# A change to a kernel

A Trainium2 kernel in raw Bass. Each change is traced through the code before it is run; then its result is given, and at the end why.

## The inputs

From the reference program:

~~~python
kernel_name = 'mk_xattn_ffn_d1_seqx_r4_87dd29'
~~~

The reference program's inputs, by name, type and shape:

~~~text
x: float32 [4, 512, 512]
ctx_1024: float32 [4, 512, 256]
L0_xattn_in_proj_w: float32 [512, 256]
L0_xattn_conv_w: float32 [512, 4]
L0_xattn_conv_b: float32 [512]
L0_xattn_x_proj_w: float32 [48, 512]
L0_xattn_dt_proj_w: float32 [512, 16]
L0_xattn_dt_proj_b: float32 [512]
L0_xattn_A_log: float32 [512, 16]
L0_xattn_D: float32 [512]
L0_ffn_w_gate: float32 [2048, 512]
L0_ffn_w_up: float32 [2048, 512]
L0_ffn_w_down: float32 [512, 2048]
L0_ffn_ln_weight: float32 [2048]
~~~

## The kernel

This version passes the check below. Parts that the changes do not touch are left out, as marked.

~~~python
from contextlib import ExitStack
import concourse.bass as bass
from concourse import mybir
F32 = mybir.dt.float32
BF16 = mybir.dt.bfloat16
ALU = mybir.AluOpType
ACT = mybir.ActivationFunctionType
AX = mybir.AxisListType
P = 128
NB, L, E = 4, 512, 512
DM, DS, DR, TAPS = 256, 16, 16, 4
KE = E // P
KL = L // P
KM = DM // P
INNER = 2048
KI = INNER // P
NJ = INNER // 512
TILES = NB * KL
B_AT, C_AT, XD = 32, 48, 64
LN_EPS, Q_EPS, RMS_EPS = 1e-5, 1e-5, 1e-6
EARLY = 3
RING = 4
DIAG = (1, 4, 6, 11, 13, 15)
MAGIC = 1.5 * 2.0 ** 23
WELEMS = float(INNER * E)
class Steps:
    def __init__(self, eng, sem):
        self.eng, self.sem, self.n = eng, sem, 0
    def done(self, ins):
        ins.then_inc(self.sem, 1)
        self.n += 1
    def wait(self):
        self.eng.wait_ge(self.sem, self.n)
def tile(n):
    return 0 <= n < TILES
def mixer_ffn(nc, x, ctx_t, in_t, conv_w, conv_b, xp_t, dt_t, dt_b, a_log, d_skip, w_all, ln_w, out):
    es = ExitStack()
    with es:
        def sb(name, shape, dt=F32):
            return es.enter_context(nc.sbuf_tensor(name, shape, dt))
        def sem(name):
            return es.enter_context(nc.semaphore(name))
        arena = sb("arena", [P, 203 * 256])
        def part(at, kib):
            return arena[:, at * 256:(at + kib) * 256]
# ... lines 46 to 48 left out
        def gate_rows(b):
            return x_all[:, b * KL:(b + 1) * KL, :]
# ... lines 51 to 57 left out
        W_AT = ((128, 136, 144, 152), (64, 72, 80, 88), (96, 104, 96, 104))
        WD_AT = (32, 40, 48, 56)
        def w_full(at):
            return part(at, 8)
        def w_cut(at):
            return part(at, 8).bitcast(BF16).rearrange("p (h a n) -> p h a n", h=2, a=2)[:, :, 0, :]
        def halves(ap):
            return ap.rearrange("p (h n) -> p h n", h=2)
# ... lines 66 to 75 left out
        def wd(c):
            return w_cut(WD_AT[c // 4])[:, c % 4 // 2, c % 2 * 512:c % 2 * 512 + 512]
# ... lines 78 to 114 left out
        ps = es.enter_context(nc.psum_tensor("ps", [P, 8, 512], F32))
        G_BANK, U_BANK, DOWN_BANK = (4, 6, 0), (5, 7, 1), (2, 3)
        ps_q = ps[:, 6:8, :].rearrange("p a n -> p (a n)").bitcast(BF16).rearrange("p (k n) -> p k n", k=KI)
        def ps_end(half):
            return ps[:, half, :].bitcast(BF16).rearrange("p (k n) -> p k n", k=KI // 2)
        c_dram = nc.dram_tensor("c_rows", [NB, DS, L], F32).ap()
        wq_dram = nc.dram_tensor("w_ternary", [8, P, INNER], BF16).ap()
        names = """consts_loaded proj_loaded conv_loaded in_loaded started consts_set act_consts dve_consts
# ... lines 123 to 125 left out
            w_staged wd_scaled wd_cut a_ready dA_ready dB_ready dBu_ready scan_done p_ready p_added y_done y_gated
            lnw_loaded wg_loaded wu_loaded var_ready rstd_ready bias_ready xn_ready s1_ready x_rounded q1_ready p_last
            g_psum u_psum sg_ready h_ready ssq_ready p2_ready aq_ready tq_ready q_ready
            identb_ready qT_psum qT_copied qT_end ssq_end_ready fin_end down_psum down_scaled fin_done dve_steps act_steps pool_steps""".split()
        S = {n: sem(n) for n in names}
# ... lines 131 to 140 left out
        LAST = NB * DS - 1
        ACT_SUMMED, DVE_SUMMED = (4, 5, 5), (0, 3, 7)
        DVE_CUT, ACT_CUT = ((0, 1), (0, 2), (1, 0)), ((0, 0), (0, 3), (1, 1), (1, 2), (1, 3))
        FFN_STEPS = range(TILES)
        END = TILES - 1
        def hold(eng, *waits):
            for name, v in zip(waits[0::2], waits[1::2]):
                if v > 0:
                    eng.wait_ge(S[name] if isinstance(name, str) else name, v)
        UNIT_USERS = (("conv", 0, 0), ("conv", 0, 1), ("conv", 1, 0), ("conv", 1, 1), ("conv", 2, 0), ("conv", 2, 1),
# ... lines 151 to 154 left out
        def two(kind, b, h):
            at = UNIT_USERS.index((kind, b, h)) % 3 * 2
            return ps[:, at:at + 2, :]
        def unit_read(kind, b, h):
            n = b * 2 + h + 1
            return {"conv": ("conv_steps", n * 6), "dt": ("delta_ready", delta_count(b, h)), "z": ("szT_ready", n),
                    "du": ("duT_ready", n)}[kind]
        def delta_count(b, h):
            return b // 2 * 4 + h * 2 + b % 2 + 1
        def is_diag(k):
            return k % DS in DIAG
        def slot(k):
            return len([j for j in range(k) if is_diag(j) == is_diag(k)]) % 2
        def slot_free(k):
            same = [j for j in range(k) if is_diag(j) == is_diag(k)]
            return same[-2] * KE + KE if len(same) > 1 else 0
        def xn(t):
            return xn_early[:, t, :] if t < EARLY else xn_late[:, t % 2, :]
        def q1(t):
            return (q1_early if t < EARLY else q1_late)[:, t % EARLY, :]
        def added(k, half):
            if k % DS == DS - 1 and half == 1:
                return "y_done", (k // DS + 1) * KL
            return "p_added", k * 2 + half + 1 - k // DS
        def flat(ap):
            return ap.rearrange("p k l -> p (k l)")
        block = es.enter_context(nc.Block())
        @block.sync
        def _(sp):
            def load(dst, src, s):
                sp.dma_start(dst, src).then_inc(S[s], 16)
            ctx_v = ctx_t.rearrange("(k p) n -> p k n", p=P)
            x_v = x.rearrange("b (k p) n -> p b k n", p=P)
            def load_x(b):
                sp.dma_start(gate_rows(b), x_v[:, b, :, :]).then_inc(x_loaded[b], 16)
            def load_ctx(b):
                sp.dma_start(ctx[:, :, b * L:b * L + L], ctx_v[:, :, b * L:b * L + L]).then_inc(ctx_loaded[b], 16)
            load_ctx(0)
            load(in_s, in_t.rearrange("(k p) n -> p k n", p=P), "in_loaded")
            load(cw[:], conv_w.rearrange("(k p) n -> p k n", p=P), "conv_loaded")
            with nc.allow_non_contiguous_dma("one column for each channel"):
                load(cb[:], conv_b.rearrange("(k p) -> p k", p=P), "conv_loaded")
            load_x(0)
            def load_weight(w, k):
                sp.dma_start(w_full(W_AT[w][k]), w_all[w * 4 + k, :, :]).then_inc(w_loaded[w][k], 16)
            def store_weight(w, k):
                if (w, k) in ACT_CUT:
                    sp.wait_ge(S["w_staged_act"], ACT_CUT.index((w, k)) + 1)
                else:
                    sp.wait_ge(S["w_staged"], DVE_CUT.index((w, k)) + 1)
                sp.dma_start(halves(wq_dram[w * 4 + k, :, :]), w_cut(W_AT[w][k])).then_inc(wq_stored[w][k], 16)
            def store_c(g):
                sp.wait_ge(S["xdbl_ready"], g + 1)
                for j in range(2):
                    sp.dma_start(c_dram[2 * g + j, :, :], xdbl[j * XD + C_AT:j * XD + XD, g, :]
                                 ).then_inc(S["c_stored"], 16)
            load_weight(0, 0)
            load_ctx(1)
            load_weight(0, 1)
            load_weight(0, 2)
            load_ctx(2)
            load_weight(0, 3)
            load_x(1)
            load_ctx(3)
            load_weight(1, 0)
            load_weight(1, 1)
            load_x(2)
            load_weight(1, 2)
            load_weight(1, 3)
            load_x(3)
            load(a_neg[:], a_log.rearrange("(k p) n -> p k n", p=P), "consts_loaded")
            with nc.allow_non_contiguous_dma("one column for each channel"):
                load(dsk[:], d_skip.rearrange("(k p) -> p k", p=P), "consts_loaded")
            store_weight(0, 0)
            store_weight(0, 1)
            sp.wait_ge(S["in_proj_done"], NB * 2)
            load_weight(2, 0)
            load_weight(2, 1)
            store_weight(0, 2)
            store_c(0)
            store_c(1)
            store_weight(0, 3)
            sp.wait_ge(S["w_summed"], 4)
            load_weight(2, 2)
            store_weight(1, 0)
            sp.wait_ge(S["w_summed"], 5)
            load_weight(2, 3)
            store_weight(1, 1)
            store_weight(1, 2)
            store_weight(1, 3)
            sp.wait_ge(S["c_stored"], 16 * NB)
            def load_c(k):
                s, n = k % 2, k // 2
                hold(sp, "p_ready", k - 1)
                sp.dma_start(c_bc[:, s, :], c_dram[k // DS, k % DS, :].partition_broadcast(P)
                             ).then_inc(c_loaded[s], 16)
            load_c(0)
            load_c(1)
            def load_ternary(dst, w, k, s):
                sp.wait_ge(wq_stored[w][k], 16)
                load(dst[:, k, :], wq_dram[w * 4 + k, :, :], s)
            def load_down(k):
                sp.dma_start(w_full(WD_AT[k]), w_all[8 + k, :, :]).then_inc(wd_loaded[k], 16)
            def turn_q1(t):
                sp.wait_ge(S["q1_ready"], t + 1)
                sp.dma_start(q1T[:, t, :, :], q1(t), transpose=True).then_inc(q1T_done[t], 16)
            def turn_q(t):
                sp.wait_ge(S["q_ready"], t + 1)
                hold(sp, "down_psum", t - 1)
                sp.dma_start(q2T[:, t % 2, :, :], q2[:, t % 2, :], transpose=True).then_inc(qT_done[t % 2], 16)
            out_v = out.rearrange("b (k p) n -> p (b k) n", p=P)
            for b in range(NB):
                for n in range(DS):
                    if b * DS + n > 1:
                        load_c(b * DS + n)
                    if n >= 4 and n % 2 == 0 and n < 12 and b > 0:
                        k = n // 2 - 2
                        sp.wait_ge(S["y_gated"], b * KL)
                        if b == 1:
                            load_ternary(wg, 0, k, "wg_loaded")
                        if b == 2:
                            load_ternary(wu, 1, k, "wu_loaded")
                        if b == 3 and k < 2:
                            load_down(k)
                        if b == 3 and k == 2:
                            load(lnw, ln_w.partition_broadcast(P), "lnw_loaded")
                    if b == 3 and n == 12:
                        hold(sp, *added(b * DS + 8, 0))
                        load_down(3)
                    if b == 3 and n in (9, 13):
                        turn_q1(n // 4 - 2)
            sp.wait_ge(S["dA_ready"], NB * DS * KE)
            load_down(2)
            def store_out(t):
                if t == END:
                    sp.wait_ge(S["fin_end"], 1)
                else:
                    sp.wait_ge(S["fin_done"], t + 1)
                sp.dma_start(out_v[:, t, :], o_s[:, t % 2, :]).then_inc(out_stored[t % 2], 16)
            turn_q1(2)
            for t in range(TILES + 3):
                if tile(t - 3):
                    store_out(t - 3)
                if tile(t - 1) and t - 1 < END - 1:
                    turn_q(t - 1)
                if tile(t + 2) and t + 2 >= EARLY:
                    turn_q1(t + 2)
            for s in range(2):
                sp.wait_ge(out_stored[s], 16 * (TILES // 2))
        @block.gpsimd
        def _(pool):
            own = Steps(pool, S["pool_steps"])
            own.done(nc.gpsimd.memset(ident[:], 0.0))
            own.wait()
            nc.gpsimd.affine_select(out=ident[:], in_=ident[:], compare_op=ALU.not_equal, fill=1.0, base=0,
                                    pattern=[[-1, P]], channel_multiplier=1).then_inc(S["consts_set"], 1)
            nc.gpsimd.memset(mhalf[:], -0.5).then_inc(S["consts_set"], 1)
            own.done(nc.gpsimd.memset(row16[:], 0.0))
            own.wait()
            own.done(nc.gpsimd.affine_select(out=row16[:], in_=row16[:], compare_op=ALU.not_equal, fill=1.0, base=-DR,
                                             pattern=[[0, 1]], channel_multiplier=1))
            own.wait()
            nc.gpsimd.affine_select(out=row16[:], in_=row16[:], compare_op=ALU.not_equal, fill=1.0, base=-XD - DR,
                                    pattern=[[0, 1]], channel_multiplier=1).then_inc(S["consts_set"], 1)
            def load(dst, src, s):
                nc.gpsimd.dma_start(dst, src).then_inc(S[s], 16)
            xp_v = xp_t.rearrange("(k p) n -> p k n", p=P)
            pool.wait_ge(S["started"], 1)
            load(xp_s[:, :, 0:DR], xp_v[:, :, 0:DR], "proj_loaded")
            load(xp_s[:, :, B_AT:XD], xp_v[:, :, DR:DR + 2 * DS], "proj_loaded")
            for at in (0, XD):
                load(dt_s[at:at + DR, :], dt_t, "proj_loaded")
                load(dt_s[at + DR:at + DR + 1, :], dt_b.rearrange("(a n) -> a n", a=1), "proj_loaded")
            def x_power(b):
                pool.wait_ge(S["x_var"], b + 1)
                nc.gpsimd.tensor_tensor(rstd_x[:, b, :], var_x[:, b, :], mhalf[:, 0:KE],
                                        ALU.pow).then_inc(S["x_rstd"], 1)
                pool.wait_ge(S["x_rstd"], b + 1)
            def x_norm(b):
                for k in range(KE):
                    row = x_all[:, b * KE + k, :]
                    nc.gpsimd.tensor_scalar(row, row, mv_x[:, b, k, 0:1], rstd_x[:, b, k:k + 1], ALU.subtract,
                                            ALU.mult).then_inc(S["x_normed"], 1)
            def du(b):
                pool.wait_ge(S["delta_ready"], delta_count(b, 1))
                if b < 2:
                    pool.wait_ge(wq_stored[0][b], 16)
                else:
                    pool.wait_ge(S["duT_psum"], (b - 2) * 2 + 2)
                nc.gpsimd.tensor_tensor(du_s[:, b % 2, :, :], delta_u[:, b, 0, :, :], delta_u[:, b, 1, :, :],
                                        ALU.mult).then_inc(S["du_ready"], 1)
            for b in range(3):
                x_power(b)
                x_norm(b)
            du(0)
            du(1)
            x_power(3)
            x_norm(3)
            du(2)
            du(3)
            pool.wait_ge(S["consts_loaded"], 16 * 2)
            for k in range(KE):
                nc.gpsimd.tensor_scalar(skip[:, k, :], ident[:], dsk[:, k:k + 1], None,
                                        ALU.mult).then_inc(S["skip_ready"], 1)
            def product(k):
                s = k % 2
                pool.wait_ge(c_loaded[s], (k // 2 + 1) * 16)
                pool.wait_ge(S["scan_done"], k * KE + KE)
                nc.gpsimd.tensor_tensor(hs[:, k % RING, :, :], hs[:, k % RING, :, :],
                                        c_bc[:, s:s + 1, :].to_broadcast([P, KE, L]),
                                        ALU.mult).then_inc(S["p_ready"], 1)
            x_v = x.rearrange("b (k p) n -> p b k n", p=P)
            def add_x(b):
                pool.wait_ge(S["y_gated"], (b + 1) * KL)
                nc.gpsimd.dma_start(gate_rows(b), x_v[:, b, :, :], accum_op=ALU.add).then_inc(x1_added[b], 16)
            def power(n, first, last):
                hold(pool, "var_ready", n)
                nc.gpsimd.tensor_tensor(rstd2[:, first:last], var2[:, first:last], mhalf[:, first:last],
                                        ALU.pow).then_inc(S["rstd_ready"], 1)
            for b in range(NB):
                for n in range(DS):
                    if b * DS + n < LAST:
                        product(b * DS + n)
                    if n == 3 and b > 0:
                        add_x(b - 1)
                    if b == NB - 1 and n % 4 == 0 and n // 4 < EARLY:
                        power(n // 4 + 1, 0, 1)
                    if b == NB - 1 and n in (6, 10):
                        t = n // 4 - 1
                        pool.wait_ge(S["x_rounded"], t + 1)
                        nc.gpsimd.tensor_scalar(q1(t), xn(t), MAGIC, 127.0, ALU.subtract,
                                                ALU.min).then_inc(S["q1_ready"], 1)
            add_x(NB - 1)
            def weigh(t, s, half):
                hold(pool, "h_ready", t * 4 + 2 * half + 2, "q_ready", t - 1)
                w = slice(half * 1024, half * 1024 + 1024)
                nc.gpsimd.tensor_tensor(p2[:, s, w], h2[:, s, w], lnw[:, w], ALU.mult).then_inc(S["p2_ready"], 1)
            def weigh_end(j):
                hold(pool, "h_ready", END * 4 + j + 1, "q_ready", END - 1)
                w = slice(j * 512, j * 512 + 512)
                nc.gpsimd.tensor_tensor(p2[:, END % 2, w], h2[:, END % 2, w], lnw[:, w],
                                        ALU.mult).then_inc(S["p2_ready"], 1)
            def add_rows(t):
                pool.wait_ge(S["down_scaled"], t + 1)
                nc.gpsimd.tensor_tensor(o_s[:, t % 2, :], o_s[:, t % 2, :], x_all[:, t, :],
                                        ALU.add).then_inc(S["fin_done"], 1)
            pool.wait_ge(S["lnw_loaded"], 16)
            for t in FFN_STEPS:
                if tile(t - 1) or tile(t + 3):
                    power(EARLY + t + 1, 0 if tile(t + 3) else 1, 2 if tile(t - 1) else 1)
                if t < END:
                    weigh(t, t % 2, 0)
                    weigh(t, t % 2, 1)
                    if tile(t - 2):
                        add_rows(t - 2)
            for j in range(NJ):
                weigh_end(j)
            power(EARLY + END + 2, 1, 2)
            add_rows(END - 2)
            add_rows(END - 1)
        @block.scalar
        def _(act):
            own = Steps(act, S["act_steps"])
            act.wait_ge(S["conv_loaded"], 16 * 2)
            def last_tap(b, h):
                act.wait_ge(S["in_proj_done"], b * 2 + h + 1)
                for j in range(2):
                    k = 2 * h + j
                    nc.scalar.activation(delta_u[:, b, 1, k, :], two("conv", b, h)[:, j, :], ACT.Identity,
                                         bias=cb[:, k:k + 1],
                                         scale=cw[:, k, TAPS - 1:TAPS]).then_inc(S["tap0_done"], 1)
            def silu_u(b):
                act.wait_ge(S["conv_steps"], (b + 1) * 12)
                u = flat(delta_u[:, b, 1])
                nc.scalar.activation(u, u, ACT.Silu).then_inc(S["u_ready"], 1)
            def silu_z(b, h):
                act.wait_ge(S["szT_psum"], b * 2 + 2)
                nc.scalar.activation(gate_rows(b)[:, 2 * h:2 * h + 2, :], two("z", b, h),
                                     ACT.Silu).then_inc(S["szT_ready"], 1)
            def sum_weight(w, k):
                act.wait_ge(w_loaded[w][k], 16)
                own.done(nc.scalar.activation(w_junk, w_full(W_AT[w][k]), ACT.Abs,
                                              accum_out=wstat[:, w * 4 + k:w * 4 + k + 1]))
                own.wait()
                act.sem_inc(S["w_summed_act"], 1)
            def scale_weight(w, k):
                act.wait_ge(S["w_inv_ready"], w + 1)
                nc.scalar.activation(w_full(W_AT[w][k]), w_full(W_AT[w][k]), ACT.Identity, bias=magic[:],
                                     scale=winv[:, w:w + 1]).then_inc(S["w_scaled"], 1)
            def cut_weight(w, k):
                act.wait_ge(S["w_scaled"], w * 4 + k + 1)
                nc.scalar.activation(w_cut(W_AT[w][k]), halves(w_full(W_AT[w][k])), ACT.Sign,
                                     bias=minus_magic[:]).then_inc(S["w_staged_act"], 1)
            def keep_xdbl(g):
                act.wait_ge(S["xdbl_psum"], g + 1)
                nc.scalar.activation(xdbl[:, g, :], ps[:, 6, :], ACT.Identity,
                                     bias=row16[:]).then_inc(S["xdbl_ready"], 1)
            def keep_bT(g):
                act.wait_ge(S["bT_psum"], g + 1)
                nc.scalar.activation(bT[:, 2 * g:2 * g + 2, :, :], ps[:, 7, :].rearrange(
                    "p (k j n) -> p j k n", k=KL, j=2)[:, :, :, B_AT:C_AT], ACT.Copy).then_inc(S["bT_ready"], 1)
            def softplus(b, h):
                act.wait_ge(S["v_psum"], delta_count(b, h))
                nc.scalar.activation(delta_u[:, b, 0, 2 * h:2 * h + 2, :], two("dt", b, h),
                                     ACT.Softplus).then_inc(S["delta_ready"], 1)
            act.preload_act_table_set("silu_and_others")
            last_tap(0, 0)
            sum_weight(0, 0)
            last_tap(0, 1)
            sum_weight(0, 1)
            last_tap(1, 0)
            sum_weight(0, 2)
            last_tap(1, 1)
            sum_weight(0, 3)
            last_tap(2, 0)
            silu_u(0)
            act.wait_ge(S["dve_consts"], 2)
            scale_weight(0, 0)
            silu_u(1)
            last_tap(2, 1)
            last_tap(3, 0)
            cut_weight(0, 0)
            scale_weight(0, 1)
            sum_weight(1, 2)
            scale_weight(0, 2)
            last_tap(3, 1)
            act.wait_ge(S["consts_set"], 3)
            keep_xdbl(0)
            silu_u(2)
            scale_weight(0, 3)
            silu_u(3)
            cut_weight(0, 3)
            act.preload_act_table_set("softplus")
            softplus(0, 0)
            softplus(1, 0)
            keep_xdbl(1)
            softplus(0, 1)
            softplus(1, 1)
            keep_bT(0)
            softplus(2, 0)
            softplus(3, 0)
            softplus(2, 1)
            scale_weight(1, 0)
            softplus(3, 1)
            keep_bT(1)
            act.preload_act_table_set("silu_and_others")
            silu_z(0, 0)
            silu_z(0, 1)
            scale_weight(1, 1)
            scale_weight(1, 2)
            silu_z(1, 0)
            cut_weight(1, 1)
            silu_z(1, 1)
# ... lines 508 to 520 left out
            def norm(t):
                hold(act, "bias_ready", t + 1, "q1_ready", t - 1 if t > EARLY + 1 else 0)
                nc.scalar.activation(xn(t), x_all[:, t, :], ACT.Identity, bias=bia[:],
                                     scale=rstd2[:, 0:1]).then_inc(S["xn_ready"], 1)
            for b in range(NB):
                for n in range(DS):
# ... lines 527 to 538 left out
                    for i in range(KE):
                        hold(act, "scan_done", (k - 2) * KE + i + 1)
                        nc.scalar.activation(dA[:, s, i, :], delta_u[:, b, 0, i, :], ACT.Exp,
                                             scale=a_neg[:, i, n:n + 1]).then_inc(S["dA_ready"], 1)
                    if b == NB - 1 and n >= 4 and n % 4 == 0:
                        norm(n // 4 - 1)
                    if b == NB - 1 and n >= 6 and n % 4 == 2:
                        t = n // 4 - 1
                        act.wait_ge(S["s1_ready"], t + 1)
                        nc.scalar.activation(xn(t), xn(t), ACT.Identity, bias=magic[:],
                                             scale=s1[:]).then_inc(S["x_rounded"], 1)
            act.preload_act_table_set("silu_and_others")
            act.wait_ge(S["w_inv_ready"], 3)
            DOWN_ORDER = (0, 1, 3, 2)
            def scale_down(n):
                k = DOWN_ORDER[n]
                act.wait_ge(wd_loaded[k], 16)
                nc.scalar.activation(w_full(WD_AT[k]), w_full(WD_AT[k]), ACT.Identity, bias=magic[:],
                                     scale=winv[:, 2:3]).then_inc(S["wd_scaled"], 1)
            def cut_down(n):
                k = DOWN_ORDER[n]
                act.wait_ge(S["wd_scaled"], n + 1)
                nc.scalar.activation(w_cut(WD_AT[k]), halves(w_full(WD_AT[k])), ACT.Sign,
                                     bias=minus_magic[:]).then_inc(S["wd_cut"], 1)
            def round_x(t):
                act.wait_ge(S["s1_ready"], t + 1)
                nc.scalar.activation(xn(t), xn(t), ACT.Identity, bias=magic[:], scale=s1[:]).then_inc(S["x_rounded"], 1)
            for n in range(2):
                scale_down(n)
                cut_down(n)
            scale_down(2)
            def scale_rows(t):
                hold(act, "down_psum", t + 1, out_stored[t % 2], t // 2 * 16)
                nc.scalar.activation(o_s[:, t % 2, :], ps[:, DOWN_BANK[t % 2], :], ACT.Copy,
                                     scale=dsc[:, t:t + 1]).then_inc(S["down_scaled"], 1)
            def silu(t, j):
                i = t * 4 + j
                hold(act, "g_psum", i + 1, "h_ready", i - 1)
                nc.scalar.activation(sg[:, j % 2, :], ps[:, G_BANK[i % 3], :], ACT.Silu,
                                     scale=scales[:, t, 0:1]).then_inc(S["sg_ready"], 1)
            for t in FFN_STEPS:
# ... lines 580 to 600 left out
                if tile(t - 1):
                    hold(act, "aq_ready", t)
                    nc.scalar.activation(p2[:, 1 - s, :], p2[:, 1 - s, :], ACT.Identity, bias=magic[:],
                                         scale=aq[:, t - 1:t]).then_inc(S["tq_ready"], 1)
                if tile(t + 2) and t + 2 >= EARLY:
                    round_x(t + 2)
                if tile(t):
# ... lines 608 to 628 left out
        def _(dve):
            own = Steps(dve, S["dve_steps"])
            def step(ins):
                own.done(ins)
                own.wait()
            nc.vector.memset(xp_s, 0.0).then_inc(S["started"], 1)
            step(nc.vector.memset(ones[:], 1.0))
            nc.vector.memset(magic[:], MAGIC).then_inc(S["dve_consts"], 1)
            nc.vector.memset(minus_magic[:], -MAGIC).then_inc(S["dve_consts"], 1)
            def conv(b, h):
                v = delta_u[:, b, 1, :, :]
# ... lines 640 to 651 left out
            def sum_weight(w, k):
                dve.wait_ge(w_loaded[w][k], 16)
                nc.vector.tensor_reduce(out=wstat[:, w * 4 + k:w * 4 + k + 1], in_=w_full(W_AT[w][k]), axis=AX.X,
                                        op=ALU.add, apply_absolute_value=True).then_inc(S["w_summed"], 1)
            def mean_weight(w):
                dve.wait_ge(S["w_total"], w + 1)
                m = wmean[:, w:w + 1]
                nc.vector.tensor_reduce(out=wsum[:, w:w + 1], in_=ps[:, 7, 0:4], axis=AX.X,
                                        op=ALU.add).then_inc(S["w_added"], 1)
                dve.wait_ge(S["w_added"], w + 1)
                nc.vector.tensor_scalar(m, wsum[:, w:w + 1], 1.0 / WELEMS, Q_EPS, ALU.mult,
                                        ALU.max).then_inc(S["w_mean_done"], 1)
                dve.wait_ge(S["w_mean_done"], w + 1)
                nc.vector.reciprocal(winv[:, w:w + 1], m).then_inc(S["w_inv_ready"], 1)
            def cut_weight(w, k):
                dve.wait_ge(S["w_scaled"], w * 4 + k + 1)
                out = w_cut(W_AT[w][k])
                nc.vector.tensor_scalar(out, halves(w_full(W_AT[w][k])), MAGIC, 1.0, ALU.subtract,
                                        ALU.min).then_inc(S["w_cut"], 1)
                dve.wait_ge(S["w_cut"], DVE_CUT.index((w, k)) + 1)
                nc.vector.tensor_scalar(out, out, -1.0, None, ALU.max).then_inc(S["w_staged"], 1)
            def x_stats(b):
                dve.wait_ge(x_loaded[b], 16)
                for k in range(KE):
                    own.done(nc.vector.bn_stats(bst_x[:, k, :], x_all[:, b * KE + k, :]))
                own.wait()
                for k in range(KE):
                    own.done(nc.vector.bn_aggr(mv_x[:, b, k, :], bst_x[:, k, :]))
                own.wait()
                nc.vector.tensor_scalar(var_x[:, b, :], mv_x[:, b, :, 1], LN_EPS, None,
                                        ALU.add).then_inc(S["x_var"], 1)
            def keep_duT(b, h):
                dve.wait_ge(wq_stored[1][b], 16)
                dve.wait_ge(S["duT_psum"], b * 2 + h + 1)
                nc.vector.tensor_copy(turned[:, b, 2 * h:2 * h + 2, :], two("du", b, h)).then_inc(S["duT_ready"], 1)
# ... lines 687 to 708 left out
            keep_duT(0, 0)
            keep_duT(0, 1)
            sum_weight(2, 2)
            sum_weight(2, 3)
            keep_duT(1, 0)
            mean_weight(2)
            keep_duT(1, 1)
            keep_duT(2, 0)
            keep_duT(2, 1)
            keep_duT(3, 0)
            keep_duT(3, 1)
            nc.vector.tensor_copy(identb[:], ident[:]).then_inc(S["identb_ready"], 1)
            dve.wait_ge(S["act_consts"], 1)
            nc.vector.tensor_scalar(a_neg[:], a_neg[:], -1.0, None, ALU.mult).then_inc(S["a_ready"], 1)
            for k in range(4):
                dve.wait_ge(wq_stored[0][k], 16)
            def scan(k):
                for i in range(KE):
                    if k >= RING:
                        hold(dve, *added(k - RING, i // 2))
                    dve.wait_ge(S["dA_ready"], k * KE + i + 1)
                    dve.wait_ge(S["dBu_ready"], k * KE + i + 1)
                    nc.vector.tensor_tensor_scan(out=hs[:, k % RING, i, :], data0=dA[:, k % 2, i, :],
                                                 data1=ps[:, 4 + i, :], initial=0.0, op0=ALU.mult,
                                                 op1=ALU.add).then_inc(S["scan_done"], 1)
                    if k >= DS and k % DS == 2 and i == 1:
                        gate_y(k // DS - 1)
            def gate_y(b):
                for c in range(KL):
                    row = x_all[:, b * KL + c, :]
                    dve.wait_ge(S["y_done"], b * KL + c + 1)
                    nc.vector.tensor_tensor(row, ps[:, c, :], row, ALU.mult).then_inc(S["y_gated"], 1)
            def variance(n, chain):
                if n is not None:
                    dve.wait_ge(x1_added[n // KL], 16)
                    step(nc.vector.bn_stats(bst[:], x_all[:, n, :]))
                    own.done(nc.vector.bn_aggr(mv[:], bst[:]))
                if chain is not None:
                    dve.wait_ge(S["ssq_ready"], chain + 1)
                    own.done(nc.vector.tensor_scalar(var2[:, 1:2], ssq[:, chain:chain + 1], scales[:, chain, 1:2],
                                                     1.0 / INNER, ALU.mult, ALU.mult))
                own.wait()
                if n is not None:
                    own.done(nc.vector.tensor_scalar(var2[:, 0:1], mv[:, 1:2], LN_EPS, None, ALU.add))
                if chain is not None:
                    own.done(nc.vector.tensor_scalar(var2[:, 1:2], var2[:, 1:2], scales[:, chain, 1:2], RMS_EPS,
                                                     ALU.mult, ALU.add))
                own.wait()
                dve.sem_inc(S["var_ready"], 1)
            def bias(n):
                dve.wait_ge(S["rstd_ready"], n)
                nc.vector.tensor_scalar(bia[:], mv[:, 0:1], rstd2[:, 0:1], -1.0, ALU.mult,
                                        ALU.mult).then_inc(S["bias_ready"], 1)
            def scale_hidden(h):
                one = slice(h, h + 1)
                dve.wait_ge(S["rstd_ready"], EARLY + h + 2)
                own.wait()
                own.done(nc.vector.tensor_scalar(crm[:, one], rstd2[:, 1:2], scales[:, h, 1:2], None, ALU.mult))
                if h == END:
                    own.done(nc.vector.tensor_scalar(amax[:, one], half_max[:, 0:1], half_max[:, 1:2],
                                                     half_max[:, 2:3], ALU.max, ALU.max))
                else:
                    own.done(nc.vector.tensor_scalar(amax[:, one], half_max[:, 0:1], half_max[:, 1:2], None, ALU.max))
                own.wait()
                step(nc.vector.tensor_scalar(mx[:, one], amax[:, one], crm[:, one], Q_EPS, ALU.mult, ALU.max))
                step(nc.vector.reciprocal(aq[:, one], mx[:, one]))
                nc.vector.tensor_scalar(aq[:, one], aq[:, one], crm[:, one], 127.0, ALU.mult,
                                        ALU.mult).then_inc(S["aq_ready"], 1)
                own.done(nc.vector.tensor_scalar(dsc[:, one], mx[:, one], 1.0 / 127.0, wmean[:, 2:3], ALU.mult,
                                                 ALU.mult))
            def scale_row(x):
                own.wait()
                dve.wait_ge(S["xn_ready"], x + 1)
                step(nc.vector.tensor_reduce(out=am[:], in_=xn(x), axis=AX.X, op=ALU.max, apply_absolute_value=True))
                step(nc.vector.tensor_scalar(am[:], am[:], Q_EPS, None, ALU.max))
                own.done(nc.vector.reciprocal(s1[:], am[:]))
                for w in range(2):
                    own.done(nc.vector.tensor_scalar(scales[:, x, w:w + 1], wmean[:, w:w + 1], am[:], 1.0 / 127.0,
                                                     ALU.mult, ALU.mult))
                own.wait()
                step(nc.vector.tensor_scalar(s1[:], s1[:], 127.0, None, ALU.mult))
                dve.sem_inc(S["s1_ready"], 1)
            def cut_x(t):
                dve.wait_ge(S["x_rounded"], t + 1)
                if t >= 2 * EARLY:
                    dve.wait_ge(q1T_done[t - EARLY], 16)
                nc.vector.tensor_scalar(q1(t), xn(t), MAGIC, 127.0, ALU.subtract, ALU.min).then_inc(S["q1_ready"], 1)
            def biggest(t, half):
                dve.wait_ge(S["p2_ready"], t * 2 + half + 1)
                own.done(nc.vector.tensor_reduce(
                    out=half_max[:, half:half + 1], in_=p2[:, t % 2, half * 1024:half * 1024 + 1024], axis=AX.X,
                    op=ALU.max, apply_absolute_value=True))
            def biggest_end(part_of, first, last):
                dve.wait_ge(S["p2_ready"], END * 2 + last)
                own.done(nc.vector.tensor_reduce(
                    out=half_max[:, part_of:part_of + 1], in_=p2[:, END % 2, first * 512:last * 512], axis=AX.X,
                    op=ALU.max, apply_absolute_value=True))
            def gated_up(t, j):
                dve.wait_ge(S["sg_ready"], t * 4 + j + 1)
                dve.wait_ge(S["u_psum"], t * 4 + j + 1)
                nc.vector.tensor_tensor(h2[:, t % 2, j * 512:(j + 1) * 512], sg[:, j % 2, :], ps[:, U_BANK[(t * 4 + j) % 3], :],
                                        ALU.mult).then_inc(S["h_ready"], 1)
            for b in range(NB):
                for n in range(DS):
                    scan(b * DS + n)
                    t = n // 4
                    if b == NB - 1 and n % 4 == 0 and t > 0:
                        scale_row(t - 1)
                    if b == NB - 1 and n % 4 == 0 and t < EARLY:
                        variance(t, None)
                    if b == NB - 1 and n % 4 == 2 and t < EARLY:
                        bias(t + 1)
            dve.wait_ge(S["p_ready"], LAST)
            dve.wait_ge(c_loaded[LAST % 2], (LAST // 2 + 1) * 16)
            dve.wait_ge(S["scan_done"], LAST * KE + KE)
            for half in range(2):
                rows = slice(2 * half, 2 * half + 2)
                nc.vector.tensor_tensor(hs[:, LAST % RING, rows, :], hs[:, LAST % RING, rows, :],
                                        c_bc[:, LAST % 2:LAST % 2 + 1, :].to_broadcast([P, 2, L]),
                                        ALU.mult).then_inc(S["p_last"], 1)
            cut_x(2)
            gated_up(0, 0)
            gate_y(NB - 1)
            for t in FFN_STEPS:
                s = t % 2
                if tile(t) and t > 0:
                    gated_up(t, 0)
                if tile(t - 1) or tile(t + 3):
                    variance(t + 3 if tile(t + 3) else None, t - 1 if tile(t - 1) else None)
                if tile(t - 1):
                    biggest(t - 1, 1)
                if tile(t):
                    gated_up(t, 1)
                x_row = t + 2 if tile(t + 2) and t + 2 >= EARLY else None
                if tile(t - 1):
                    scale_hidden(t - 1)
                if x_row is not None:
                    scale_row(x_row)
                if tile(t + 3):
                    bias(EARLY + t + 1)
                if tile(t):
                    gated_up(t, 2)
                if t == END:
                    biggest_end(0, 0, 2)
                if tile(t - 1):
                    dve.wait_ge(S["tq_ready"], t)
                    hold(dve, qT_done[1 - s], (t - 1) // 2 * 16)
                    nc.vector.tensor_scalar(q2[:, 1 - s, :], p2[:, 1 - s, :], MAGIC, 127.0, ALU.subtract,
                                            ALU.min).then_inc(S["q_ready"], 1)
                if x_row is not None:
                    cut_x(x_row)
                gated_up(t, 3)
                if t < END:
                    biggest(t, 0)
            biggest_end(1, 2, 3)
            dve.wait_ge(S["ssq_ready"], END + 1)
            step(nc.vector.tensor_scalar(var_end[:], ssq[:, END:END + 1], scales[:, END, 1:2], 1.0 / INNER, ALU.mult,
                                         ALU.mult))
            own.done(nc.vector.tensor_scalar(var_end[:], var_end[:], scales[:, END, 1:2], RMS_EPS, ALU.mult, ALU.add))
            dve.wait_ge(S["ssq_end_ready"], 1)
            own.done(nc.vector.tensor_scalar(ssq_end[:], ssq_end[:], scales[:, END, 1:2], 1.0 / INNER, ALU.mult,
                                             ALU.mult))
            own.wait()
            step(nc.vector.tensor_scalar(var2[:, 1:2], ssq_end[:], scales[:, END, 1:2], var_end[:], ALU.mult, ALU.add))
            dve.sem_inc(S["var_ready"], 1)
            biggest_end(2, 3, 4)
            scale_hidden(END)
            dve.wait_ge(qT_done[END % 2], END // 2 * 16)
            for half in range(2):
                w = slice(half * 1024, half * 1024 + 1024)
                dve.wait_ge(S["tq_ready"], END + half + 1)
                nc.vector.tensor_scalar(q2[:, END % 2, w], p2[:, END % 2, w], MAGIC, 127.0, ALU.subtract,
                                        ALU.min).then_inc(S["q_ready"], 1)
            dve.wait_ge(S["qT_psum"], 3)
            nc.vector.tensor_copy(q2T[:, END % 2, 8:16, :], ps_end(1)).then_inc(S["qT_end"], 1)
            dve.wait_ge(S["down_psum"], TILES)
            dve.wait_ge(out_stored[END % 2], END // 2 * 16)
            nc.vector.scalar_tensor_tensor(out=o_s[:, END % 2, :], in0=ps[:, DOWN_BANK[END % 2], :],
                                           scalar=dsc[:, END:END + 1], in1=x_all[:, END, :], op0=ALU.mult,
                                           op1=ALU.add).then_inc(S["fin_end"], 1)
        @block.tensor
        def _(pe):
            mm = nc.tensor.matmul
            def take(kind, b, h):
                before = UNIT_USERS.index((kind, b, h)) - 3
                if before >= 0:
                    hold(pe, *unit_read(*UNIT_USERS[before]))
                return two(kind, b, h)
            def conv(b, h):
                pe.wait_ge(ctx_loaded[b], 16)
                to = take("conv", b, h)
                for j in range(2):
                    k = 2 * h + j
                    for c in range(KM):
                        last = mm(to[:, j, :], in_s[:, c, k * P:(k + 1) * P], ctx[:, c, b * L:(b + 1) * L],
                                  start=(c == 0), stop=(c == KM - 1))
                last.then_inc(S["in_proj_done"], 1)
            def project(g):
                pe.wait_ge(S["u_ready"], 2 * g + 2)
                hold(pe, "xdbl_ready", g)
                for k in range(KE):
                    for j in range(2):
                        last = mm(ps[j * XD:j * XD + XD, 6, :], xp_s[:, k, :], delta_u[:, 2 * g + j, 1, k, :],
                                  start=(k == 0), stop=(k == KE - 1))
                last.then_inc(S["xdbl_psum"], 1)
            def turn_xdbl(g):
                pe.wait_ge(S["xdbl_ready"], g + 1)
                for c in range(KL):
                    last = nc.tensor.transpose(ps[:, 7, c * P:(c + 1) * P], xdbl[:, g, c * P:(c + 1) * P], ident[:])
                last.then_inc(S["bT_psum"], 1)
            def delta_in(b, h):
                pe.wait_ge(S["xdbl_ready"], b // 2 + 1)
                to = take("dt", b, h)
                rows = slice(b % 2 * XD, b % 2 * XD + DR + 1)
                for i in range(2):
                    k = 2 * h + i
                    last = mm(to[:, i, :], dt_s[rows, k * P:(k + 1) * P], xdbl[rows, b // 2, :], start=True, stop=True)
                last.then_inc(S["v_psum"], 1)
            def turn_z(b, h):
                pe.wait_ge(S["x_normed"], b * KE + KE)
                to = take("z", b, h)
                for j in range(2):
                    c = 2 * h + j
                    for k in range(KE):
                        last = nc.tensor.transpose(to[:, j, k * P:(k + 1) * P],
                                                   x_all[:, b * KE + k, c * P:(c + 1) * P], ident[:])
                last.then_inc(S["szT_psum"], 1)
            def turn_du(b, h):
                pe.wait_ge(S["du_ready"], b + 1)
                to = take("du", b, h)
                for j in range(2):
                    c = 2 * h + j
                    for k in range(KE):
                        last = nc.tensor.transpose(to[:, j, k * P:(k + 1) * P],
                                                   du_s[:, b % 2, k, c * P:(c + 1) * P], ident[:])
                last.then_inc(S["duT_psum"], 1)
            def total(w):
                hold(pe, "w_summed_act", ACT_SUMMED[w], "w_summed", DVE_SUMMED[w])
                mm(ps[:, 7, 0:4], ones[:], wstat[:, w * 4:w * 4 + 4], start=True, stop=True).then_inc(S["w_total"], 1)
            pe.wait_ge(S["in_loaded"], 16)
            conv(0, 0)
# ... lines 950 to 997 left out
            def turn(k, i):
                pe.wait_ge(S["dB_ready"], k * KL + KL)
                hold(pe, "scan_done", (k - 1) * KE + i + 1)
                for c in range(KL):
                    to = ps[:, 4 + i, c * P:(c + 1) * P]
                    if is_diag(k):
                        last = mm(to, turned[:, k // DS, c, i * P:(i + 1) * P], dgB[:, slot(k), c, :], start=True,
                                  stop=True)
                    else:
                        last = nc.tensor.transpose(to, dB[:, slot(k), c, i * P:(i + 1) * P], ident[:])
                last.then_inc(S["dBu_ready"], 1)
            def add(k, i):
# ... lines 1010 to 1014 left out
                for c in range(KL):
                    if n == 0 and i == 0:
                        hold(pe, "y_gated", (b - 1) * KL + c + 1)
                    last = mm(ps[:, c, i * P:(i + 1) * P], hs[:, k % RING, i, c * P:(c + 1) * P], ident[:],
                              start=(n == 0 and i == 0), stop=(n == DS - 1), is_transpose=True,
                              skip_group_check=True)
                    if n == DS - 1 and i == KE - 1:
                        last.then_inc(S["y_done"], 1)
                    elif c == KL - 1 and i % 2 == 1:
                        last.then_inc(S["p_added"], 1)
            def add_skip(b, i, c):
                if b == 0 and c == 0:
                    pe.wait_ge(S["skip_ready"], i + 1)
                mm(ps[:, c, i * P:(i + 1) * P], delta_u[:, b, 1, i, c * P:(c + 1) * P], skip[:, i, :], start=False,
                   stop=False, skip_group_check=True)
# ... lines 1030 to 1040 left out
            def gate_and_up(t, j):
                i = t * 4 + j
                if j == 0:
                    pe.wait_ge(q1T_done[t], 16)
                hold(pe, "h_ready", i - 2)
                for bank, w, done in ((G_BANK[i % 3], wg, "g_psum"), (U_BANK[i % 3], wu, "u_psum")):
                    for c in range(KE):
                        last = mm(ps[:, bank, :], q1T[:, t, c, :], w[:, c, j * 512:(j + 1) * 512],
                                  start=(c == 0), stop=(c == KE - 1))
                    last.then_inc(S[done], 1)
            def down(t, first, end):
                hold(pe, "down_scaled", t - 1)
                for c in range(first, end):
                    last = mm(ps[:, DOWN_BANK[t % 2], :], q2T[:, t % 2, c, :], wd(c), start=(c == 0), stop=(c == KI - 1))
                if end == KI:
                    last.then_inc(S["down_psum"], 1)
# ... lines 1057 to 1064 left out
            for t in FFN_STEPS:
                for j in range(NJ):
                    if tile(t) and t * 4 + j > 1:
                        gate_and_up(t, j)
                    if j == 2 and tile(t - 2):
                        pe.wait_ge(qT_done[t % 2], ((t - 2) // 2 + 1) * 16)
                        pe.wait_ge(S["wd_cut"], 4)
                        down(t - 2, 0, KI)
            def turn_end(t, to, first):
                for c in range(to.shape[1]):
                    last = nc.tensor.transpose(to[:, c, :], q2[:, t % 2, (first + c) * P:(first + c + 1) * P], identb[:])
                last.then_inc(S["qT_psum"], 1)
# ... lines 1077 to 1092 left out
def kernel(**inputs):
# ... lines 1094 to 1115 left out
    args = [nc.dram_tensor(k, v.shape, mybir.dt.from_np(v.dtype), kind="ExternalInput").ap() for k, v in arrays.items()]
    out = nc.dram_tensor("out", (NB, L, E), F32, kind="ExternalOutput").ap()
# ... lines 1118 to 1120 left out
~~~

## The check

Each version is built for the chip and then run in the instruction-level simulator with its race detector on. The run must end, and the outputs must be finite and agree with the reference within bounds. A version can fail by a data race, a semaphore race, a deadlock, NaN or inf, wrong values, a read of memory that it has not written, or a refusal by the build. The simulator fills memory that was never written with NaN and refuses most reads of bytes that still belong to an earlier tile.

## Change 1, to the kernel above

~~~diff
--- before.py
+++ after.py
@@ -281,8 +281,8 @@
                     if b == 3 and n == 12:
                         hold(sp, *added(b * DS + 8, 0))
                         load_down(3)
-                    if b == 3 and n in (9, 13):
-                        turn_q1(n // 4 - 2)
+                    if b == 3 and n == 9:
+                        turn_q1(0)
             sp.wait_ge(S["dA_ready"], NB * DS * KE)
             load_down(2)
             def store_out(t):
@@ -291,6 +291,7 @@
                 else:
                     sp.wait_ge(S["fin_done"], t + 1)
                 sp.dma_start(out_v[:, t, :], o_s[:, t % 2, :]).then_inc(out_stored[t % 2], 16)
+            turn_q1(1)
             turn_q1(2)
             for t in range(TILES + 3):
                 if tile(t - 3):
@@ -375,16 +376,16 @@
                 for n in range(DS):
                     if b * DS + n < LAST:
                         product(b * DS + n)
-                    if n == 3 and b > 0:
-                        add_x(b - 1)
+                    if n == 3 and b == NB - 1:
+                        add_x(0)
                     if b == NB - 1 and n % 4 == 0 and n // 4 < EARLY:
                         power(n // 4 + 1, 0, 1)
-                    if b == NB - 1 and n in (6, 10):
-                        t = n // 4 - 1
-                        pool.wait_ge(S["x_rounded"], t + 1)
-                        nc.gpsimd.tensor_scalar(q1(t), xn(t), MAGIC, 127.0, ALU.subtract,
+                    if b == NB - 1 and n == 6:
+                        pool.wait_ge(S["x_rounded"], 1)
+                        nc.gpsimd.tensor_scalar(q1(0), xn(0), MAGIC, 127.0, ALU.subtract,
                                                 ALU.min).then_inc(S["q1_ready"], 1)
-            add_x(NB - 1)
+            for b in range(1, NB):
+                add_x(b)
             def weigh(t, s, half):
                 hold(pool, "h_ready", t * 4 + 2 * half + 2, "q_ready", t - 1)
                 w = slice(half * 1024, half * 1024 + 1024)
@@ -826,6 +827,7 @@
                 nc.vector.tensor_tensor(hs[:, LAST % RING, rows, :], hs[:, LAST % RING, rows, :],
                                         c_bc[:, LAST % 2:LAST % 2 + 1, :].to_broadcast([P, 2, L]),
                                         ALU.mult).then_inc(S["p_last"], 1)
+            cut_x(1)
             cut_x(2)
             gated_up(0, 0)
             gate_y(NB - 1)
~~~

### Trace

1. The diff, hunk by hunk.
 - Sync loop: `turn_q1(1)` no longer runs at b=3, n=13. Only `turn_q1(0)` stays, at n=9. This touches `q1_ready`, `q1T` and `q1T_done[1]`.
 - Sync tail: `turn_q1(1)` is issued after `load_down(2)`, before `turn_q1(2)`.
 - Pool loop: `add_x(b - 1)` at n=3 of b=1, 2, 3 becomes `add_x(0)` at b=3, n=3 only. This touches `y_gated`, `x1_added[0..2]` and `x_all`.
 - Pool loop: the `q1(1)` rounding at n=10 is dropped; `q1(0)` at n=6 stays.
 - Pool tail: `add_x(1)`, `add_x(2)`, `add_x(3)` run in a row.
 - Vector: `cut_x(1)` is added before `cut_x(2)`, writing `q1_early[:, 1]` and incrementing `q1_ready`.

2. Sync hunks: does the later `turn_q1(1)` starve anything? It waits `q1_ready` >= 2. The increments in order are Pool `q1(0)` (1), Vector `cut_x(1)` (2), Vector `cut_x(2)` (3). Before it stand `load_c(63)`, which holds `p_ready` >= 62, and the wait `dA_ready` >= 256. Neither needs `q1T_done[1]`, whose printed reader is `gate_and_up(1, 0)`. This closes: the total is still three before the FFN loop, and the order of turns is still 0, 1, 2.

3. `q1_ready` is incremented by two engines. Can `cut_x(1)` come before Pool's increment and meet the wait for 1? Vector passes `dve.wait_ge(S["p_ready"], LAST)` = 63 first. Pool issues `product(62)` after the `q1(0)` instruction of n=6. The Pool queue is in order, and `product(62)` increments `p_ready` at its completion, so Vector's wait covers the earlier `q1(0)`. The sync engine orders it as well: `turn_q1(0)` at n=9 waits `q1_ready` >= 1, and sync comes to `load_c(63)` only afterwards; Vector waits `c_loaded[1]` >= (63 // 2 + 1) * 16 = 512, whose last 16 come from that load. The first increment therefore precedes `cut_x(1)`. This closes.

4. `cut_x(1)` operands: `dve.wait_ge(S["x_rounded"], 2)`, then a read of `xn(1)` in `xn_early` and a write of `q1_early[:, 1]`. It is the same operation as `cut_x(2)`, SBUF to SBUF, legal on Vector. `x_rounded` reaches 2 at n=10 of b=3 on the scalar engine. For t=1 < 2*EARLY no earlier transpose needs waiting for. Through `xn`, row 1 has no later writer, since t >= EARLY uses `xn_late`. This closes.

5. `add_x(1)` to `add_x(3)` at the tail: who needs them? `variance(n, ...)` has `dve.wait_ge(x1_added[n // KL], 16)`. In the FFN loop, t=0 gives n=3, group 0; t=1 gives n=4, group 1; t=5 gives n=8, group 2. The tail adds wait `y_gated` >= 8, 12 and 16, and `gate_y(NB - 1)` stands before the FFN loop on Vector. `gate_y(3)` needs `y_done` only, so these three adds form no loop with Vector among the printed lines. The tail part closes.

6. `add_x(0)` at b=3, n=3: who needs `x1_added[0]` earliest? Vector runs, for b=3, `scan(48)` and then, with n=0 and t=0, `if b == NB - 1 and n % 4 == 0 and t < EARLY: variance(t, None)`. That is `variance(0, None)`, whose first line is `dve.wait_ge(x1_added[0], 16)`. The only increments of `x1_added[0]` are in `add_x(0)`.
 - In the earlier version, Pool issued `add_x(0)` at b=1, n=3, with k=19. Its wait was `y_gated` >= 4, met by `gate_y(0)` inside `scan(18)`. So it was in flight long before k=48.
 - Now Pool must get through `product(48)` to `product(51)` first.

7. Pool by hand from k=48. `product(48)` waits `scan_done` >= 48*4+4 = 196, which `scan(48)` gives. Then n=0 satisfies `n % 4 == 0 and n // 4 < EARLY`, so `power(1, 0, 1)` runs `hold(pool, "var_ready", 1)`. The only source of the first `var_ready` is `dve.sem_inc(S["var_ready"], 1)` at the end of `variance(0, None)`. That one stands at `x1_added[0]` >= 16. Pool is stopped at n=0 and never comes to n=3.

8. Might another route free it? Even without `power`, `product(49)` waits `scan_done` >= 200, and `scan(49)` stands behind `variance(0, None)` on Vector's in-order queue. Two separate edges therefore lead back to the same stop:
 - Vector waits on `x1_added[0]`, which needs Pool at n=3.
 - Pool waits on `var_ready` >= 1, which needs Vector past that wait.
 No sync or scalar instruction printed increments either semaphore, and the printed `add_x` is Pool's alone. The cycle does not depend on timing.

9. Is anything wrong met before k=48? Up to there the change only removes `add_x(0)` and `add_x(1)` at b=1 and b=2. That takes two accumulating DMAs away from `x_all` rows already gated. Among the printed lines no wait on `x1_added` occurs before b=3, so no value, race or unwritten read is introduced earlier. No shape or space changes, so a refusal by the rules has no ground.

10. Weighing: the `q1` move closes by the `p_ready`, `c_loaded` and `x_rounded` waits, and the tail adds close by `y_gated`. The delayed `add_x(0)` does not close. Vector stops after `scan(48)` at `x1_added[0]` with value 0, and Pool stops at `var_ready` with value 0. The other engines then run dry behind `scan_done` and `p_ready`. This is certain on every schedule, so the forecast is a deadlock.

Verdict before the run: it deadlocks (chance of passing: 2 in 100).

### Result

The version deadlocked.

~~~text
DeadlockException: Deadlock detected!
simulate(): machine quiescent with 37 timeline(s) still parked — deadlock:
  core 0 I-1600: parked on SemWait { wait: SyncWait { sync_type: semaphore, id: 145, ant_name: Some("scan_done"), wait_mode: sem_ge_imm, wait_value: Some(197), wait_reg: None }, receive_overhead_ns: 8 }
  core 0 I-228: parked on SemWait { wait: SyncWait { sync_type: semaphore, id: 146, ant_name: Some("p_ready"), wait_mode: sem_ge_imm, wait_value: Some(50), wait_reg: None }, receive_overhead_ns: 0 }
  core 0 I-3186: parked on SemWait { wait: SyncWait { sync_type: semaphore, id: 192, ant_name: Some("x1_added0"), wait_mode: sem_ge_imm, wait_value: Some(16), wait_reg: None }, receive_overhead_ns: 7 }
[cut]
~~~

## Trying a fix

Steps 6 and 7 found it: `x1_added0` at 16 is the wait in `variance(0, None)`; `scan_done` 197 and `p_ready` 50 ask for `scan(49)` and `product(49)`. The message is cut before any `var_ready` line. `add_x(0)` must precede `power(1, 0, 1)`; n=0 keeps it late.

~~~diff
--- before.py
+++ after.py
@@ -377,5 +377,5 @@
                     if b * DS + n < LAST:
                         product(b * DS + n)
-                    if n == 3 and b == NB - 1:
+                    if n == 0 and b == NB - 1:
                         add_x(0)
                     if b == NB - 1 and n % 4 == 0 and n // 4 < EARLY:
~~~

Pool now issues `add_x(0)` after `product(48)`, which needs only `scan(48)`, and before `power(1, 0, 1)`. Its `y_gated` wait for 4 was met in block 1, so `x1_added[0]` reaches 16 without `variance(0, None)`. Counts and storage stay as they were. The remaining risk is a fault hidden behind the deadlock, such as left-out storage shared with `xn_early` row 1, now read later; the neighbouring row 2 lives as long, which makes that unlikely. Chance of passing: 90 in 100.

The patched version passed the check.

The run confirms that `add_x(0)` at n=0 ends the deadlock; it was not run on a chip. It cures the fault and adds no wait. Given up: this add comes three products earlier than the change set it, though still far later than before the change. "needs only `scan(48)`" is false: `product(48)` also waits `c_loaded[0]` >= 400. The moved `q1(1)` and tail adds were tested together, so no single hunk is proven alone.

## Why change 1 failed

The rule that decides the case comes from the code: a wait must not precede, on its own queue, work that the increments it needs depend on. Before the change, Pool issued `add_x(0)` after `product(19)`; its `y_gated` wait was met by `gate_y(0)` inside `scan(18)`, so the add could finish without `variance`. A chip would hang too by the same waits (not run).

The trace in hindsight. Steps 6 and 7 decided it, and both hold. Step 8's other route, `product(49)` behind `scan(49)`, recounts correctly; the two edges that the step lists are the two halves of one cycle, and this route is not among them. The message bears out Vector's stop and that `product(49)` never completed; Pool's `var_ready` stop rests on the code. The moved `cut_x(1)`, `turn_q1(1)` and the tail adds of steps 2 to 5 remain in the patched version, so its pass bears out that together they neither deadlock nor race under the checker. Step 8 limits itself to the printed instructions, while steps 6 and 7 name the only sources without that limit though some lines are left out; the result agrees with them.

To carry over. When an instruction that increments a semaphore is moved later on its queue, find the first wait that needs that increment, then check that every wait now ahead of the moved instruction can be met while the waiting engine is stopped there.
